# A change to a kernel

A Trainium2 kernel in raw Bass. Each change is traced through the code before it is run; then its result is given, and at the end why.

## The inputs

From the reference program:

~~~python
kernel_name = 'mk_macaron_d2_jaxref_r8_5c6e75'
~~~

The reference program's inputs, by name, type and shape:

~~~text
L0_attn_x: float32 [8, 512, 128]
L0_attn_A: float32 [32, 32]
L0_attn_Bm: float32 [32, 32]
L0_attn_C: float32 [128, 32]
L0_attn_D: float32 [128]
L0_attn_W_in: float32 [32, 128]
L0_attn_b_in: float32 [32]
L0_ffn_gate_w: float32 [8, 128]
L0_ffn_w1: float32 [8, 128, 512]
L0_ffn_b1: float32 [8, 512]
L0_ffn_w2: float32 [8, 512, 128]
L0_ffn_b2: float32 [8, 128]
L1_attn_w_qkv: float32 [128, 384]
L1_attn_w_out: float32 [128, 128]
L1_ffn_ln_gamma: float32 [128]
L1_ffn_ln_beta: float32 [128]
L1_ffn_mu: float32 [128, 16, 16]
L1_ffn_scale: float32 [1]
L1_ffn_w1: float32 [16, 128, 32]
L1_ffn_b1: float32 [16, 32]
L1_ffn_w2: float32 [16, 32, 128]
L1_ffn_b2: float32 [16, 128]
~~~

## The kernel

This version passes the check below. Parts that the changes do not touch are left out, as marked.

~~~python
from contextlib import ExitStack
import concourse.bass as bass
import numpy as np
from concourse import mybir
F32 = mybir.dt.float32
BF16 = mybir.dt.bfloat16
I32 = mybir.dt.int32
ALU = mybir.AluOpType
ACT = mybir.ActivationFunctionType
AX = mybir.AxisListType
P = 128
B, S, D = 8, 512, 128
T = B * S // P
TB = S // P
N = 32
NJ = P // N
LEVELS = 9
E, F = 8, 512
FC = F // P
ROWS = T + E - 1
# ... lines 21 to 25 left out
STACK = DH * len(Q_PART)
# ... lines 27 to 34 left out
C_ALL = C_ONE + 256
R_COS, R_SIN, R_MQ, R_MK, R_ALL = 0, S, 2 * S, 2 * S + P, 2 * S + 2 * P
def shape_constants():
# ... lines 38 to 40 left out
    c[:, C_EM:C_EM + E * T] = np.repeat(np.arange(E) - E, T)
# ... lines 42 to 65 left out
class Chain:
    def __init__(self, engine, sem, n=0):
        self.engine, self.sem, self.n = engine, sem, n
    def mark(self, instruction):
        instruction.then_inc(self.sem, 1)
        self.n += 1
    def sync(self):
        self.engine.wait_ge(self.sem, self.n)
    def __call__(self, instruction):
        self.mark(instruction)
        self.sync()
def build(nc, a, consts, rotary, out, xhat_dram, yrow_dram, stages="fsf"):
    ctx = ExitStack()
    with ctx:
        def sb(name, shape, dt=F32):
            return ctx.enter_context(nc.sbuf_tensor(name, shape, dt))
        def sem(name):
            return ctx.enter_context(nc.semaphore(name))
        psum = ctx.enter_context(nc.psum_tensor("psum", [P, 8 * 512], F32))
        bank = [psum[:, 512 * i:512 * i + 512] for i in range(8)]
        psum_pair = [psum[:, 1024 * i + 1024:1024 * i + 2048] for i in range(2)]
        x = sb("x", [P, T, D])
        cst = sb("cst", [P, C_ALL])
        ident = cst[:, C_ID:C_ID + P]
# ... lines 90 to 95 left out
        xh = sb("xh", [P, 8, D])
# ... lines 97 to 108 left out
        w1 = arena2[:, 0:4096].rearrange("p (e f) -> p e f", e=E)
        w2 = arena2[:, 4096:8192].rearrange("p (e c d) -> p e c d", e=E, c=FC)
        b1rows = arena2[:, 8192:10240].bitcast(BF16)
        b2rows = arena2[:, 10240:10752].bitcast(BF16)
# ... lines 113 to 115 left out
        gateT = sb("gateT", [P, E])
        gate_rows = arena4[0:E, 6400:6400 + D]
        r_log = carve(arena4, 0, (E, T))
        r_exp = carve(arena4, 256, (E, T))
        r_eq = carve(arena4, 512, (E, T))
        r_one = carve(arena4, 768, (E, T))
        r_onebf = carve(arena4, 5840, (E, T), BF16)
        r_tot = carve(arena4, 1024, (E, T))
        r_scan = carve(arena4, 1280, (E, T))
        r_t = carve(arena4, 1536, (8, T))
        r_e = sb("r_e", [P, 8, E])
        r_ti = sb("r_ti", [P, 3, T], I32)
        r_ei = sb("r_ei", [P, 2, E], I32)
        expert_cmp = carve(arena4, 5248, (ROWS, E))[0:1]
# ... lines 130 to 137 left out
        xg = carve(arena4, 1792, (AHEAD, D))
# ... lines 139 to 141 left out
        yg = carve(arena4, 4864, (3, D))
        yback = arena[:, 0:T * D].rearrange("p (t d) -> p t d", t=T)
        win_rows = arena3[0:N, 9600:9728]
        win_z = carve(arena3, 8448, (NJ, P))
        bm_rows = carve(arena3, 9472, (NJ, N))[0:N]
        bm_diag = arena3[:, 9216:9344]
        c_rows = carve(arena3, 9344, (NJ, N))
        c_diag = carve(arena3, 7936, (NJ, D))
        b_in = sb("b_in", [P, 1])
        d_rep = arena3[:, 9728:9856]
        a_pow = carve(arena3, 6144, (LEVELS, 64 + P))
        a_powT = carve(arena3, 8960, (2, P))
# ... lines 154 to 157 left out
        gamma = sb("gamma", [P, D])
        beta = sb("beta", [P, D])
        mscale = sb("mscale", [P, 1])
        mw1 = sb("mw1", [P, ME, MH])
        mw2 = sb("mw2", [P, MG, D])
        mb1 = sb("mb1", [P, MG])
        mb2 = sb("mb2", [P, 2, D])
        xn = carve(arena3, 0, (T, D))
        square = carve(arena4, 0, (8, D))
# ... lines 167 to 170 left out
        slot_in = carve(arena2, 10240, (2, D))
# ... lines 172 to 184 left out
        ident_bf = sb("ident_bf", [P, P], BF16)
        wqkv = sb("wqkv", [P, 3 * D])
        wqk = sb("wqk", [P, 4, P])
        wout = sb("wout", [P, D])
        q_stack = [carve(arena, 4096 * i, (H, S), BF16) for i in range(2)]
        k_stack = [carve(arena2, 4096 * i, (H, S), BF16) for i in range(2)]
        prob_e = [carve(arena3, TB * E_LEN * i, (TB, E_LEN)) for i in range(2)]
        v_aug = [carve(arena4, 2048 * i, (TB, H, 32)) for i in range(2)]
        o_t = [carve(arena4, 4096 + 2048 * i, (TB, S)) for i in range(2)]
        raw = sb("raw", [P, 2, S])
        rope = carve(arena2, 8192, (2, S))
        cut = sb("cut", [P, 2, 3, S], BF16)
        neg_m = sb("neg_m", [P, 2, TB, H])
        m_left = sb("m_left", [P, TB, DH])
        m_cut = sb("m_cut", [P, 2, TB, 3, H // 2], BF16)
        m_rows = carve(arena2, 10240, (2, S), BF16)[0:3 * H // 2]
        o_den = sb("o_den", [P, H])
        o_tok = carve(arena2, 9216, (TB, D))
        o_hd = arena2[:, 9728:9728 + S]
        attw_in, att_w = sem("attw_in"), sem("att_w")
        mixw_in, mix_set = sem("mixw_in"), [sem(f"mix_set{i}") for i in range(4)]
        x_in = [sem(f"x_in{i}") for i in range(4)]
        cst_in, w1_in, w2_in, bias_in, biasrow_in = (sem(n) for n in (
            "cst_in", "w1_in", "w2_in", "bias_in", "biasrow_in"))
# ... lines 209 to 215 stand in the diff
            if "a" in stages:
                sp.dma_start(rot[:], rotary).then_inc(attw_in, 16)
                sp.dma_start(wqkv[:], a["L1_attn_w_qkv"]).then_inc(attw_in, 16)
                sp.dma_start(wout[:], a["L1_attn_w_out"]).then_inc(attw_in, 16)
            if "m" in stages:
                sp.dma_start(mu[:], a["L1_ffn_mu"].rearrange("d e s -> d (e s)")).then_inc(mixw_in, 16)
                sp.dma_start(gamma[:], a["L1_ffn_ln_gamma"].partition_broadcast(P)).then_inc(mixw_in, 16)
                sp.dma_start(beta[:], a["L1_ffn_ln_beta"].partition_broadcast(P)).then_inc(mixw_in, 16)
                sp.dma_start(mscale[:], a["L1_ffn_scale"].partition_broadcast(P)).then_inc(mixw_in, 16)
                sp.dma_start(mw1[:], a["L1_ffn_w1"].rearrange("e d h -> d e h")).then_inc(mixw_in, 16)
                for q in range(MG):
                    sp.dma_start(mw2[MH * q:MH * q + MH], a["L1_ffn_w2"].rearrange("(g q) h d -> q h g d", q=MG)[q]).then_inc(mixw_in, 16)
                    sp.dma_start(mb1[MH * q:MH * q + MH], a["L1_ffn_b1"].rearrange("(g q) h -> q h g", q=MG)[q],
                                 allow_slow_non_contiguous=True).then_inc(mixw_in, 16)
                for e in range(ME):
                    h, r = e // 8, MS * (e % 8)
# ... lines 232 to 238 stand in the diff
                mix_loads(sp)
                return
            sp.dma_start(bsplit[:, 0, 0, :], a["L0_ffn_b1"].rearrange("e f -> (e f)").rearrange("(p i) -> p i", p=P)).then_inc(bias_in, 16)
# ... lines 242 to 253 stand in the diff
                for j in range(NJ):
                    act.dma_start(bm_rows[:, j, :], a["L0_attn_Bm"]).then_inc(scanw_in, 16)
                    act.dma_start(c_rows[:, j, :], a["L0_attn_C"]).then_inc(scanw_in, 16)
                    act.dma_start(b_in[N * j:N * j + N, :], a["L0_attn_b_in"].rearrange("(n o) -> n o", o=1)).then_inc(scanw_in, 16)
                act.dma_start(d_rep[:], a["L0_attn_D"].partition_broadcast(P)).then_inc(scanw_in, 16)
                act.wait_ge(zeroed, 1)
                for j in range(NJ):
# ... lines 261 to 274 stand in the diff
            nc.vector.tensor_copy(iota_bf[:], cst[:, C_IOTA:C_IOTA + P])
            nc.vector.memset(ones_bf[:], 1.0)
            chain(nc.vector.memset(ones3[:], 0.0))
            nc.vector.memset(ones3[0:3, :], 1.0).then_inc(bf_ready, 1)
            if "f" in stages:
                dve.wait_ge(bias_in, 32)
            for w, n in ((0, 32), (1, 8)) if "f" in stages else ():
                v, left = bsplit[:, w, 0, 0:n], bsplit[:, w, 1, 0:n]
                part = [bparts[:, w, r, 0:n] for r in range(3)]
                chain(nc.vector.tensor_copy(part[0], v))
                chain(nc.vector.tensor_tensor(left, v, part[0], ALU.subtract))
# ... lines 286 to 327 stand in the diff
        stats_chain = Chain(None, sem("stats_v"))
        taken = set()
        def stats_take(dve, n, g):
            if n == len(stages) or ("take", n, g) in taken:
                return
            taken.add(("take", n, g))
            stats_chain.engine = dve
            if n == 0:
                dve.wait_ge(x_in[g], 16)
            else:
                dve.wait_ge(x_done[n], GT * g + GT)
            for t in range(GT * g, GT * g + GT):
                nc.vector.bn_stats(half_stats[:, t, :], x[:, t, :]).then_inc(stat_sem, 1)
            dve.wait_ge(stat_sem, T * n + GT * g + GT)
            c = slice(GT * g, GT * g + GT)
            me, m2e, mo, m2o = (half_stats[:, c, k] for k in (1, 2, 4, 5))
            nc.vector.tensor_tensor(st[:, 2, c], me, mo, ALU.add)
            nc.vector.tensor_tensor(st[:, 3, c], me, mo, ALU.subtract)
            stats_chain(nc.vector.tensor_tensor(st[:, 4, c], m2e, m2o, ALU.add))
            nc.vector.tensor_scalar(mean[:, c], st[:, 2, c], 0.5, None, ALU.mult)
            stats_chain(nc.vector.scalar_tensor_tensor(st[:, 5, c], st[:, 3, c], float(P // 4), st[:, 3, c], ALU.mult, ALU.mult))
            stats_chain(nc.vector.tensor_tensor(st[:, 6, c], st[:, 4, c], st[:, 5, c], ALU.add))
            scale, shift = ((1.0 + EPS) / P, EPS * EPS) if stages[n] == "m" else (1.0 / P, EPS)
            nc.vector.tensor_scalar(st[:, 7, c], st[:, 6, c], scale, shift, ALU.mult, ALU.add).then_inc(var_sem, 1)
        def stats_root(act, n, g):
            if n == len(stages) or ("root", n, g) in taken:
                return
            taken.add(("root", n, g))
            c = slice(GT * g, GT * g + GT)
            act.wait_ge(var_sem, GROUPS * n + g + 1)
            nc.scalar.activation(st[:, 8, c], st[:, 7, c], ACT.Sqrt).then_inc(root_sem, 1)
        def stats_finish(dve, n, g):
            if n == len(stages) or ("finish", n, g) in taken:
                return
            taken.add(("finish", n, g))
            c = slice(GT * g, GT * g + GT)
# ... lines 364 to 372 left out
        def normalise_scalar(act, n, s, at, copy_to, stored=None, stored_at=None):
            def tiles(g):
                act.wait_ge(ready_sem, GROUPS * n + g + 1)
                for r in range(GT):
# ... lines 377 to 380 left out
                    t = slice(GT * g + r, GT * g + r + 1)
                    nc.scalar.activation(xh[:, r, :], x[:, GT * g + r, :], ACT.Identity, bias=shift_by[:, t],
                                         scale=rstd[:, t]).then_inc(s["normed"], 1)
                for h in range(2):
                    act.wait_ge(s["turned"], at["turned"] + GT * g + TB * h + TB)
                    nc.scalar.copy(xT[:, h, :], bank[h][:]).then_inc(s["xT_ready"], 1)
            stats_root(act, n, 0)
            for g in range(1, GROUPS):
                stats_root(act, n, g)
                tiles(g - 1)
            tiles(GROUPS - 1)
        FFN_COUNTS = dict(v=0, normed=T, turned=T, xT_ready=B, gated=B, log_ready=1, exp_ready=1,
                          one_ready=1, ranked=1, hot_ready=1, inverted=1, rows_ready=1, expert_ready=1, g_turned=ROWS,
                          xgT=ROWS, h_mm=ROWS, h_relu=ROWS, h_turned=ROWS, hT_ready=ROWS, y_mm=ROWS, y_ready=ROWS)
        RING_COUNTS = dict(stored=[16 * 4] * 2, gathered=[16 * len(range(i, ROWS, AHEAD)) for i in range(AHEAD)],
                           scattered=[16 * len(range(i, ROWS, 3)) for i in range(3)], back=[16] * 4)
        ffn_sems = {k: sem(f"f_{k}") for k in FFN_COUNTS}
        ffn_rings = {k: [sem(f"f_{k}{i}") for i in range(len(v))] for k, v in RING_COUNTS.items()}
        chains = {"f": 0, "m": 0}
        def ffn(n):
            s, at = ffn_sems, {k: v * stages[:n].count("f") for k, v in FFN_COUNTS.items()}
            stored, gathered, scattered, back = (ffn_rings[k] for k in RING_COUNTS)
            for k, counts in RING_COUNTS.items():
                at[k] = [v * stages[:n].count("f") for v in counts]
            def sync(sp):
                rows = xhat_dram.rearrange("(t p) d -> p t d", p=P)
                with sp.Fori(0, 4) as i:
# ... lines 408 to 413 stand in the diff
                    sp.dma_start(yback[:, 8 * q:8 * q + 8, :],
                                 yrow_dram.rearrange("(t p) d -> p t d", p=P)[:, 8 * q:8 * q + 8, :]).then_inc(back[q], 16)
            def vector(dve):
                chain = Chain(dve, s["v"], chains["f"])
                dve.wait_ge(s["gated"], at["gated"] + B)
                chain(nc.vector.tensor_copy(r_log[:], bank[2][:, 0:T * E].rearrange("p (t e) -> p e t", e=E)))
                by_token = lambda v: v.rearrange("p e t -> p t e")
                over_e = lambda v: v.unsqueeze(1).to_broadcast([P, E, T])
                over_t = lambda v: v.unsqueeze(2).to_broadcast([P, E, T])
                top, esum, prob, first, dest, lane, row = (r_t[:, k, :] for k in range(7))
                em = cst[:, C_EM:C_EM + E * T].rearrange("p (e t) -> p e t", e=E)
                chain(nc.vector.tensor_reduce(top, by_token(r_log[:]), AX.X, ALU.max))
                nc.vector.tensor_tensor(r_exp[:], r_log[:], over_e(top), ALU.subtract).then_inc(s["log_ready"], 1)
                chain(nc.vector.tensor_tensor(r_eq[:], r_log[:], over_e(top), ALU.is_equal))
                chain(nc.vector.tensor_tensor(r_scan[:], r_eq[:], em, ALU.mult))
                chain(nc.vector.tensor_reduce(first, by_token(r_scan[:]), AX.X, ALU.min))
                chain(nc.vector.tensor_tensor(r_one[:], em, over_e(first), ALU.is_equal))
                nc.vector.tensor_copy(r_onebf[:], r_one[:]).then_inc(s["one_ready"], 1)
                dve.wait_ge(s["exp_ready"], at["exp_ready"] + 1)
                chain(nc.vector.tensor_reduce(esum, by_token(r_log[:]), AX.X, ALU.add))
                chain(nc.vector.reciprocal(prob, esum))
                chain(nc.vector.tensor_scalar(prob, prob, 0.5, None, ALU.mult))
                dve.wait_ge(s["ranked"], at["ranked"] + 1)
                chain(nc.vector.tensor_copy(r_tot[:], bank[3][:, 256:512].rearrange("p (e t) -> p e t", e=E)))
                flat = lambda v: v.rearrange("p e t -> p (e t)")
                one = cst[:, C_ONE:C_ONE + 256]
# ... lines 440 to 445 left out
                nc.vector.tensor_tensor_scan(tiles_to, one[:, 0:E], tiles, 0.0, ALU.mult, ALU.add)
                chain(nc.vector.tensor_tensor_scan(cnt_to, one[:, 0:E], cnt, 0.0, ALU.mult, ALU.add))
# ... lines 448 to 464 left out
                ramp = cst[:, C_TILE:C_TILE + ROWS].unsqueeze(1).to_broadcast([P, T, ROWS])
                tcol = cst[:, C_TCOL:C_TCOL + T].unsqueeze(2).to_broadcast([P, T, ROWS])
                chain(nc.vector.tensor_tensor(tile_hot[:, 2], ramp, row.unsqueeze(2).to_broadcast([P, T, ROWS]), ALU.is_equal))
                nc.vector.tensor_tensor(tile_hot[:, 0], tile_hot[:, 2], tcol, ALU.mult)
                nc.vector.tensor_scalar(tile_hot[:, 1], tile_hot[:, 2], cst[:, C_P1:C_P1 + 1], None, ALU.mult).then_inc(s["hot_ready"], 1)
                ends = r_e[0:1, 2, :].unsqueeze(1).to_broadcast([1, ROWS, E])
                tile_no = cst[0:1, C_TILE:C_TILE + ROWS].unsqueeze(2).to_broadcast([1, ROWS, E])
                chain(nc.vector.tensor_tensor(expert_cmp[:], ends, tile_no, ALU.is_le))
                chain(nc.vector.tensor_reduce(expert_f[:], expert_cmp[:], AX.X, ALU.add))
                nc.vector.tensor_scalar(expert_of[:], expert_f[:], float(E - 1), None, ALU.min).then_inc(s["expert_ready"], 1)
# ... lines 475 to 483 left out
                    dve.wait_ge(s["h_turned"], at["h_turned"] + j + 1)
                    nc.vector.tensor_copy(hidT[:, k % 2].rearrange("p c m -> p (c m)"), bank[4 + k % 2][:]).then_inc(s["hT_ready"], 1)
                def result(j, k, used):
                    dve.wait_ge(s["y_mm"], at["y_mm"] + j + 1)
                    if later(used):
                        dve.wait_ge(scattered[k % 3], at["scattered"][k % 3] + used)
                    nc.vector.tensor_copy(yg[:, k % 3, :], bank[6 + k % 2][:, 0:D]).then_inc(s["y_ready"], 1)
                def six(i):
                    for k in range(6):
                        hidden(6 * i + k + 1, k + 1)
                        result(6 * i + k, k, 16 * (2 * i + k // 3))
                hidden(0, 0)
                peeled(dve, 0, 6, six)
                for j in range(36, ROWS):
                    if j + 1 < ROWS:
                        hidden(j + 1, j + 1)
                    result(j, j, 16 * (j // 3))
                for g in range(GROUPS):
                    dve.wait_ge(back[g], at["back"][g] + 16)
                    for t in range(GT * g, GT * g + GT):
                        nc.vector.scalar_tensor_tensor(x[:, t, :], yback[:, t, :], prob[:, t:t + 1], x[:, t, :],
                                                       ALU.mult, ALU.add).then_inc(x_done[n + 1], 1)
                    stats_after(dve, n + 1, g)
            def scalar(act):
# ... lines 508 to 513 stand in the diff
                def relu(j, k):
                    act.wait_ge(s["h_mm"], at["h_mm"] + j + 1)
                    nc.scalar.activation(hid[:, k % 2, :], bank[2 + k % 2][:], ACT.Relu).then_inc(s["h_relu"], 1)
                tokens(0, 0)
                with act.Fori(0, 6) as i:
                    for k in range(6):
                        tokens(6 * i + k + 1, k + 1)
                        relu(6 * i + k, k)
                for j in range(36, ROWS):
                    if j + 1 < ROWS:
                        tokens(j + 1, j + 1)
                    relu(j, j)
            def tensor(pe):
                if n == stages.index("f"):
                    pe.wait_ge(placed_w, 1)
                with pe.Fori(0, 4) as i:
                    for h in range(2):
                        for k in range(TB):
                            pe.wait_ge(s["normed"], at["normed"] + 8 * i + 4 * h + k + 1)
                            pe.transpose(bank[h][:, k * P:k * P + P], xh[:, 4 * h + k, :], ident).then_inc(s["turned"], 1)
                    for h in range(2):
                        pe.wait_ge(s["xT_ready"], at["xT_ready"] + 2 * i + h + 1)
                        for k in range(TB):
                            last = pe.matmul(bank[2][:, bass.ds((8 * i + 4 * h + k) * E, E)], xT[:, h, k * P:k * P + P],
                                             gateT[:], start=True, stop=True)
                        last.then_inc(s["gated"], 1)
                pe.wait_ge(bf_ready, 1)
                pe.wait_ge(s["one_ready"], at["one_ready"] + 1)
# ... lines 542 to 547 stand in the diff
                last.then_inc(s["inverted"], 1)
                pe.wait_ge(s["rows_ready"], at["rows_ready"] + 1)
                pe.wait_ge(s["expert_ready"], at["expert_ready"] + 1)
                pe.wait_ge(w1_in, 16)
                pe.wait_ge(w2_in, 16)
                pe.wait_ge(biasrow_in, 16 * 6)
                def turn_in(j, k, have):
                    pe.wait_ge(gathered[k % AHEAD], at["gathered"][k % AHEAD] + have)
                    pe.transpose(bank[k % 2][:, 0:P], xg[:, k % AHEAD, :], ident).then_inc(s["g_turned"], 1)
                def up(j, k):
                    e = pe.value_load(expert_of[0:1, bass.ds(j, 1)], min_val=0, max_val=E - 1)
                    pe.wait_ge(s["xgT"], at["xgT"] + j + 1)
                    pe.matmul(bank[2 + k % 2][:], ones3[:], b1rows[:, bass.ds(e * F, F)], start=True, stop=False)
                    pe.matmul(bank[2 + k % 2][:], xgT[:, k % 2, :], w1[:, bass.ds(e, 1), :], start=False, stop=True).then_inc(s["h_mm"], 1)
                def turn_hidden(j, k):
                    pe.wait_ge(s["h_relu"], at["h_relu"] + j + 1)
                    for c in range(FC):
                        last = pe.transpose(bank[4 + k % 2][:, c * P:c * P + P], hid[:, k % 2, c * P:c * P + P], ident)
                    last.then_inc(s["h_turned"], 1)
                def down(j, k):
                    e = pe.value_load(expert_of[0:1, bass.ds(j, 1)], min_val=0, max_val=E - 1)
                    pe.wait_ge(s["hT_ready"], at["hT_ready"] + j + 1)
                    if later(j):
                        pe.wait_ge(s["y_ready"], at["y_ready"] + j)
                    pe.matmul(bank[6 + k % 2][:, 0:D], ones3[:], b2rows[:, bass.ds(e * D, D)], start=True, stop=False)
                    for c in range(FC):
                        last = pe.matmul(bank[6 + k % 2][:, 0:D], hidT[:, k % 2, c, :], w2[:, bass.ds(e, 1), c, :],
# ... lines 575 to 612 left out
        def scan(n):
            s = {k: sem(f"s{n}_{k}") for k in (
                "v normed turned xT_ready u_mm u_kept ub_mm level_mm level_done d_added y_mm").split()}
            at = dict.fromkeys(s, 0)
            def vector(dve):
                chain = Chain(dve, s["v"])
# ... lines 619 to 621 left out
                for l in range(LEVELS):
# ... lines 623 to 635 left out
            def gpsimd(pool):
                pool.wait_ge(scanw_in, 16 * (2 + 3 * NJ))
                with pool.Fori(0, B) as b:
                    pool.wait_ge(s["normed"], TB * b + TB)
                    tiles = x[:, bass.ds(TB * b, TB), :]
                    pool.tensor_tensor(tiles, tiles, d_rep[:].unsqueeze(1).to_broadcast([P, TB, D]), ALU.add).then_inc(s["d_added"], 1)
            def scalar(act):
                normalise_scalar(act, n, s, at, xT)
                act.wait_ge(scanw_in, 16 * (2 + 3 * NJ))
# ... lines 645 to 647 left out
            def tensor(pe):
                for g in range(2):
                    with pe.Fori(0, 2) as i:
                        for h in range(2):
                            for k in range(TB):
                                pe.wait_ge(s["normed"], 16 * g + 8 * i + 4 * h + k + 1)
                                pe.transpose(bank[h][:, k * P:k * P + P], xh[:, 4 * h + k, :], ident).then_inc(s["turned"], 1)
                        for h in range(2):
                            pe.wait_ge(s["xT_ready"], 4 * g + 2 * i + h + 1)
                            for k in range(TB):
                                last = pe.matmul(bank[2 + g][:, bass.ds((2 * i + h) * P, P)], win_z[:, k, :],
                                                 xT[:, h, k * P:k * P + P], start=(k == 0), stop=(k == TB - 1))
                            last.then_inc(s["u_mm"], 1)
                for g in range(2):
                    pe.wait_ge(s["u_kept"], g + 1)
                    pe.matmul(bank[4 + g][:], bm_diag[:], half(u1, g), start=True, stop=True).then_inc(s["ub_mm"], 1)
                for l in range(LEVELS):
                    step = 1 << l
                    for g in range(2):
# ... lines 667 to 669 left out
                        if step < P:
                            pe.matmul(to[:, :, step:], a_pow[:, l, 64:], h[:, :, 0:P - step], start=True, stop=True)
                            last = pe.matmul(to[:, :, 0:step], a_pow[:, l, 32:160], h[:, :, P - step:], start=True, stop=True)
                        else:
                            shift = N * step // P
                            last = pe.matmul(to, a_pow[:, l, 64 - shift:192 - shift], h, start=True, stop=True)
                        last.then_inc(s["level_mm"], 1)
                for b in range(B):
                    if b == 0:
                        pe.wait_ge(s["level_done"], 2 * LEVELS + 1)
                    if b == 3:
                        pe.wait_ge(s["level_done"], 2 * LEVELS + 2)
                    if b >= 4:
                        pe.wait_ge(x_done[n + 1], TB * (b - 3))
                    pe.matmul(bank[4 + b % 4][:], state[:, b, :], c_diag[:].rearrange("p j d -> p (j d)"), start=True, stop=True).then_inc(s["y_mm"], 1)
# ... lines 685 to 690 left out
        mix_sems = {k: sem(f"m_{k}") for k in MIX_COUNTS}
# ... lines 692 to 699 left out
        def mix(n):
            s, at = mix_sems, {k: v * stages[:n].count("m") for k, v in MIX_COUNTS.items()}
            def vector(dve):
                chain = Chain(dve, s["v"], chains["m"])
                if n == stages.index("m"):
# ... lines 705 to 708 left out
                def unit_of(g):
                    c = slice(GT * g, GT * g + GT)
# ... lines 711 to 742 left out
                def keep_in(b):
                    dve.wait_ge(s["in_mm"], at["in_mm"] + b + 1)
                    dve.wait_ge(s["weights"], at["weights"] + b + 1)
                    for j in range(2):
                        nc.vector.tensor_scalar(slot_in[:, j, :], bank[1][:, j * D:j * D + D], inv_d[:, bass.ds(b, 1), j:j + 1], None,
# ... lines 748 to 766 left out
                for h in range(2):
                    for j in range(2):
                        dve.wait_ge(s["out_mm"], at["out_mm"] + 2 * h + j + 1)
                        nc.vector.tensor_tensor(slot_out[:, h, 4 * j:4 * j + 4, :], bank[2 + 2 * h + j][:].rearrange("p (b d) -> p b d", b=4),
                                                mb2[:, h, :].unsqueeze(1).to_broadcast([P, 4, D]), ALU.add).then_inc(s["out_kept"], 1)
                for b in range(B):
                    dve.wait_ge(s["y_mm"], at["y_mm"] + b + 1)
                    for k in range(TB):
                        t = TB * b + k
                        nc.vector.scalar_tensor_tensor(x[:, t, :], bank[Y_BANK[b % 4]][:, k * D:k * D + D], inv_c[:, t:t + 1], x[:, t, :],
# ... lines 777 to 780 left out
            def gpsimd(pool):
                def units(b):
# ... lines 783 to 785 left out
                    tiles = slice(TB * b, TB * b + TB)
                    if b >= 2:
                        pool.wait_ge(s["turned"], at["turned"] + TB * (b - 1))
                    pool.tensor_tensor(xh[:, TB * h:TB * h + TB, :], xn[:, tiles, :], st[:, 4, tiles].unsqueeze(2).to_broadcast([P, TB, D]),
# ... lines 790 to 793 left out
            def scalar(act):
                def squares(g):
# ... lines 796 to 800 left out
                    c = slice(GT * g, GT * g + GT)
                    nc.scalar.activation(st[:, 2, c], st[:, 5, c], ACT.Sqrt).then_inc(s["norm_sqrt"], 1)
                def copy_xT(b, h):
                    act.wait_ge(s["turned"], at["turned"] + TB * b + TB)
                    nc.scalar.copy(xT[:, h, :], bank[0][:]).then_inc(s["xT_ready"], 1)
# ... lines 806 to 816 left out
                def keep_c(b):
                    act.wait_ge(s["turn_c0"], at["turn_c0"] + b + 1)
                    nc.scalar.copy(combT[:, 0, bass.ds(b, 1), :], bank[6][:]).then_inc(s["kept_c0"], 1)
                def keep_d(b, h):
                    act.wait_ge(s["turn_d0"], at["turn_d0"] + b + 1)
                    nc.scalar.copy(disp[:, h, 0:2, :].rearrange("p k s -> p (k s)"), bank[6][:]).then_inc(s["kept_d0"], 1)
                def keep_slots(b):
                    act.wait_ge(s["in_turned"], at["in_turned"] + b + 1)
                    nc.scalar.copy(slotT[:, :, bass.ds(b, 1), :], bank[1][:, SLOTS:].rearrange("p (e s) -> p e s", e=ME)).then_inc(s["slotT"], 1)
# ... lines 826 to 835 left out
                if n == stages.index("m"):
# ... lines 837 to 852 left out
                for g in range(MG):
                    act.wait_ge(s["h_mm"], at["h_mm"] + g + 1)
                    for q in range(MG):
                        r = slice(MH * q, MH * q + MH)
                        nc.scalar.activation(hid_diag[r, g, :, q, :], bank[g % 2][r, 0:P].rearrange("p (b s) -> p b s", b=B), ACT.Gelu,
                                             bias=mb1[r, g:g + 1]).then_inc(s["h_gelu"], 1)
            def tensor(pe):
                if n == stages.index("m"):
                    pe.wait_ge(mix_set[0], 1)
                    pe.matmul(bank[0][:, 0:SLOTS], cst[:, C_ONE:C_ONE + P], mu_t[:, 0], start=True, stop=True).then_inc(mix_set[1], 1)
                    pe.wait_ge(mix_set[3], 1)
                def turn_tokens(b, h):
# ... lines 865 to 867 left out
                    for k in range(TB):
                        pe.transpose(bank[0][:, k * P:k * P + P], xh[:, TB * h + k, :], ident).then_inc(s["turned"], 1)
# ... lines 870 to 883 left out
                def turn_c(b, h):
                    pe.wait_ge(s["exp_c"], at["exp_c"] + TB * b + TB)
                    for j in range(2):
                        if later(b):
                            pe.wait_ge(s[f"kept_d{j}"], at[f"kept_d{j}"] + b)
                        for k in range(TB):
                            last = pe.transpose(bank[6 + j][:, k * P:k * P + P], comb[:, h, k, j * P:j * P + P], ident)
                        last.then_inc(s[f"turn_c{j}"], 1)
                def turn_d(b, h):
                    pe.wait_ge(s["exp_d"], at["exp_d"] + 2 * b + 2)
                    for m in range(2):
                        pe.wait_ge(s[f"kept_c{m}"], at[f"kept_c{m}"] + b + 1)
                        for k in range(2):
                            for j in range(2):
                                c = SLOTS * k + P * j
                                last = pe.transpose(bank[6 + m][:, c:c + P], disp_s[:, h, j, (2 * m + k) * P:(2 * m + k + 1) * P], ident)
                        last.then_inc(s[f"turn_d{m}"], 1)
                def slots_in(b, h):
                    for m in range(2):
                        pe.wait_ge(s[f"kept_d{m}"], at[f"kept_d{m}"] + b + 1)
                    for j in range(2):
                        for k in range(TB):
                            last = pe.matmul(bank[1][:, j * D:j * D + D], disp[:, h, k, j * P:j * P + P], xn[:, bass.ds(TB * b + k, 1), :],
                                             start=(k == 0), stop=(k == TB - 1))
                    last.then_inc(s["in_mm"], 1)
                def turn_slots(b):
# ... lines 910 to 912 left out
                    for j in range(2):
                        last = pe.transpose(bank[1][:, SLOTS + j * P:SLOTS + j * P + P], slot_in[:, j, :], ident)
# ... lines 915 to 947 left out
                for h in range(2):
                    pe.wait_ge(s["h_gelu"], at["h_gelu"] + MG * (2 * h + 2))
                    for j in range(2):
                        for b in range(4 * j, 4 * j + 4):
                            for g in (2 * h, 2 * h + 1):
                                r = 64 * (g % 2)
                                last = pe.matmul(bank[2 + 2 * h + j][r:r + 64, (b % 4) * D:(b % 4) * D + D],
# ... lines 955 to 957 left out
                for b in range(B):
                    if b >= 4:
                        pe.wait_ge(x_done[n + 1], TB * (b - 3))
                    for k in range(TB):
                        for j in range(2):
                            last = pe.matmul(bank[Y_BANK[b % 4]][:, k * D:k * D + D], combT[:, j, b, k * P:k * P + P], slot_out[:, j, b, :],
# ... lines 964 to 966 left out
        def attention(n):
            s = {k: sem(f"a{n}_{k}") for k in (
                "v normed misc_mm misc_read rope_v parts max_mm max_read exp_mm "
                "prob values sums_mm sums_read m_cut m_rows den set_up rope_read tick".split())}
            stack_in = [sem(f"a{n}_stack_in{i}") for i in range(2)]
            m_in = [sem(f"a{n}_m_in{i}") for i in range(2)]
# ... lines 973 to 1022 left out
            def tensor(pe):
                pe.wait_ge(att_w, 1)
                def step_(i, par, step, m):
# ... lines 1026 to 1029 left out
                    if step == "xt":
                        for k in range(TB):
                            pe.wait_ge(s["normed"], TB * (i + 1) + k + 1)
                            last = pe.transpose(to[:, k * P:k * P + P], xh[:, 4 * nxt + k, :], ident)
                    elif step[0] == "p":
                        last = pe.matmul(to[:], wqk[:, int(step[1]), :], xT[:, nxt, :], start=True, stop=True)
                    elif step == "v":
                        for k in range(TB):
                            last = pe.matmul(to[:, k * P:k * P + P], xT[:, par, k * P:k * P + P], wqkv[:, 2 * D:], start=True, stop=True)
# ... lines 1039 to 1044 left out
                    elif step[0] == "n":
                        pe.wait_ge(s["sums_read"], TB * (i - 1))
                        k = int(step[1])
                        for g in range(TB):
                            last = pe.transpose(to[:, g * P:g * P + P], o_t[par][:, g, k * P:k * P + P], ident)
                    elif step == "to":
                        for k in range(TB):
                            last = pe.transpose(to[:, k * P:k * P + P], o_tok[:, k, :], ident)
# ... lines 1053 to 1070 left out
                def exponents(i, par, hh, which):
                    prev = 1 - par
                    rows = STACK + 3
                    if hh % HALF == 0:
                        pe.wait_ge(m_in[hh // HALF], 16 * i)
                    for kind, h, u in UNITS[hh][which:which + 1]:
# ... lines 1077 to 1080 left out
                        for head, k, to in (((h, 0, bank[b0][:]), (h, 1, bank[b0 + 1][:, 0:3 * P]), (h, 3, bank[b0 + 1][:, 3 * P:])) if kind == "a"
                                            else ((h - 1, 2, bank[b0][:, 0:2 * P]), (h, 2, bank[b0][:, 2 * P:]))):
                            pe.matmul(to, k_stack[prev][0:rows, head, k * P:k * P + P], q_stack[prev][0:rows, head, k * P:], start=True, stop=False)
# ... lines 1084 to 1109 left out
            def vector(dve):
                chain = Chain(dve, s["v"])
                if n == stages.index("a"):
                    dve.wait_ge(attw_in, 48)
                    nc.vector.tensor_copy(ident_bf[:], ident)
                    nc.vector.tensor_copy(mask_q[:], rot[:, R_MQ:R_MQ + P])
                    nc.vector.tensor_copy(mask_k[:], rot[:, R_MK:R_MK + P])
                    for m in range(2):
                        w = wqkv[:, m * D:m * D + D].rearrange("p (a h d) -> p a d h", a=2, d=DH)
                        to = [wqk[:, 2 * m + r, :].rearrange("p (a d h) -> p a d h", a=2, d=DH) for r in range(2)]
                        lo, hi = slice(0, DH // 2), slice(DH // 2, DH)
# ... lines 1121 to 1125 left out
                def body(i, par):
                    for hh in range(H):
                        if maxing(i):
# ... lines 1129 to 1135 left out
                            if hh % HALF == HALF - 1:
# ... lines 1137 to 1148 left out
                                dve.sem_inc(s["m_cut"], 1)
                        for step, m in odd_jobs(i, hh):
                            if step[0] == "m":
# ... lines 1152 to 1158 left out
                                dve.sem_inc(s["misc_read"], 1)
# ... lines 1160 to 1168 left out
                            elif step == "wo":
# ... lines 1170 to 1173 left out
                                dve.sem_inc(s["misc_read"], 1)
# ... lines 1175 to 1203 left out
            def scalar(act):
# ... lines 1205 to 1207 left out
                def body(i, par):
# ... lines 1209 to 1212 left out
                    for hh in range(H):
# ... lines 1214 to 1235 left out
                        for b, g, number in groups(i, hh):
                            vpar = par if g == 3 else 1 - par
                            act.wait_ge(s["sums_mm"], number + 1)
                            nc.scalar.copy(o_t[vpar][:, g, :], bank[6][:]).then_inc(s["sums_read"], 1)
                        for step, m in odd_jobs(i, hh):
                            if step == "xt":
                                act.wait_ge(s["misc_mm"], m + 1)
                                nc.scalar.copy(xT[:, nxt, :], bank[7][:]).then_inc(s["misc_read"], 1)
                            elif step[0] == "p":
# ... lines 1245 to 1248 left out
                                nc.scalar.copy(raw[:, r % 2, :], bank[7][:]).then_inc(s["misc_read"], 1)
                            elif step == "v":
                                act.wait_ge(s["misc_mm"], m + 1)
                                act.wait_ge(s["set_up"], 6)
                                nc.scalar.copy(v_aug[par][:, :, :, 0:DH], bank[7][:].rearrange("p (k h d) -> p k h d", k=TB, h=H)).then_inc(s["values"], 1)
                                act.wait_ge(s["values"], i + 1)
                                act.sem_inc(s["misc_read"], 1)
                            elif step == "to":
                                act.wait_ge(s["misc_mm"], m + 1)
                                nc.scalar.copy(o_hd[:], bank[7][:]).then_inc(s["misc_read"], 1)
                turns(act, body)
            def gpsimd(pool):
                if n and stages[n - 1] == "m":
                    pool.wait_ge(mix_sems["h_mm"], MG * stages[:n].count("m"))
                elif n:
                    pool.wait_ge(x_done[n], T)
                pool.wait_ge(zeroed, 2)
                setup = Chain(pool, s["set_up"])
# ... lines 1267 to 1277 left out
            def rotate(pool, issue, b):
                for m in range(2):
# ... lines 1280 to 1287 left out
                    pool.sem_inc(s["rope_read"], 1)
# ... lines 1289 to 1293 left out
                    pool.sem_inc(s["tick"], 1)
# ... lines 1295 to 1298 left out
                    pool.sem_inc(s["tick"], 1)
# ... lines 1300 to 1303 left out
                pool.sem_inc(s["parts"], 1)
# ... lines 1305 to 1321 left out
                    if maxing(i):
                        maximum(i, par, 0)
                    if active(i, "xt"):
                        for half in range(2):
                            stack(i + 1, 1 - par, half)
                turns(sp, body)
            return dict(sync=sync, vector=vector, scalar=scalar, tensor=tensor, gpsimd=gpsimd)
        kinds = {"f": ffn, "s": scan, "m": mix, "a": attention}
        parts = [kinds[k](n) for n, k in enumerate(stages)]
        block = ctx.enter_context(nc.Block())
        @block.sync
        def _(sp):
            load_sync(sp)
            for part in parts:
                part["sync"](sp)
            to = out.rearrange("b (k p) d -> p (b k) d", p=P)
            for g in range(GROUPS):
                sp.wait_ge(x_done[len(stages)], GT * g + GT)
                sp.dma_start(to[:, GT * g:GT * g + GT, :], x[:, GT * g:GT * g + GT, :]).then_inc(stored_out, 16)
            sp.wait_ge(stored_out, 16 * GROUPS)
        @block.scalar
        def _(act):
            load_scalar(act)
            for part in parts:
# ... lines 1346 to 1354 stand in the diff
        def _(pool):
            setup_gpsimd(pool)
            for part in parts:
                part["gpsimd"](pool)
        @block.tensor
        def _(pe):
            setup_tensor(pe)
            for part in parts:
                part["tensor"](pe)
STAGES = "fsfmam"
def kernel(**inputs):
    import concourse.bacc as bacc
    from concourse.bass_utils import run_bass_kernel_spmd
    nc = bacc.Bacc("TRN2", target_bir_lowering=False, num_devices=1)
    arrays = {f"in_{k}": np.ascontiguousarray(v) for k, v in inputs.items()}
    arrays["in_consts"] = shape_constants()
    arrays["in_rotary"] = rotary_constants()
    ap = {k: nc.dram_tensor(k, v.shape, F32, kind="ExternalInput").ap() for k, v in arrays.items()}
    out = nc.dram_tensor("out", (B, S, D), F32, kind="ExternalOutput").ap()
    xhat_dram = nc.dram_tensor("xhat_rows", (B * S, D), F32).ap()
    yrow_dram = nc.dram_tensor("result_rows", (B * S, D), F32).ap()
    build(nc, {k[3:]: v for k, v in ap.items()}, ap["in_consts"], ap["in_rotary"], out, xhat_dram, yrow_dram, STAGES)
    return run_bass_kernel_spmd(nc, [arrays], core_ids=[0]).results[0]["out"]
~~~

## The check

Each version is built for the chip and then run in the instruction-level simulator with its race detector on. The run must end, and the outputs must be finite and agree with the reference within bounds. A version can fail by a data race, a semaphore race, a deadlock, NaN or inf, wrong values, a read of memory that it has not written, or a refusal by the build. The simulator fills memory that was never written with NaN and refuses most reads of bytes that still belong to an earlier tile.

## Change 1, to the kernel above

~~~diff
--- before.py
+++ after.py
@@ -209,7 +209,7 @@
         gate_in, scanw_in, a_in = sem("gate_in"), sem("scanw_in"), sem("a_in")
         bf_ready, zeroed, bias_cut, turned_w, placed_w = (sem(n) for n in (
             "bf_ready", "zeroed", "bias_cut", "turned_w", "placed_w"))
-        pow_mm, pow_kept = sem("pow_mm"), sem("pow_kept")
+        pow_mm, pow_kept, scan_kept = sem("pow_mm"), sem("pow_kept"), sem("scan_kept")
         stored_out, rows_zeroed = sem("stored_out"), sem("rows_zeroed")
         x_done = [sem(f"x_done{i}") for i in range(len(stages) + 1)]
         def mix_loads(sp):
@@ -232,7 +232,6 @@
                     sp.dma_start(mb2[r:r + MS, h, :], a["L1_ffn_b2"][e].partition_broadcast(MS)).then_inc(mixw_in, 16)
         def load_sync(sp):
             xin = a["L0_attn_x"].rearrange("b (k p) d -> p (b k) d", p=P)
-            sp.dma_start(cst[:], consts).then_inc(cst_in, 16)
             for i in range(4):
                 sp.dma_start(x[:, 8 * i:8 * i + 8, :], xin[:, 8 * i:8 * i + 8, :]).then_inc(x_in[i], 16)
             if "f" not in stages:
@@ -242,12 +241,14 @@
             sp.dma_start(bsplit[:, 1, 0, 0:8], a["L0_ffn_b2"].rearrange("e f -> (e f)").rearrange("(p i) -> p i", p=P)).then_inc(bias_in, 16)
             mix_loads(sp)
             sp.dma_start(w1[:], a["L0_ffn_w1"].rearrange("e d f -> d e f")).then_inc(w1_in, 16)
+        def bias_rows(sp):
             sp.wait_ge(bias_cut, 1)
             sp.wait_ge(rows_zeroed, 2)
             for r in range(3):
                 sp.dma_start(b1rows[r:r + 1, :], bparts[:, 0, r, :]).then_inc(biasrow_in, 16)
                 sp.dma_start(b2rows[r:r + 1, :], bparts[:, 1, r, 0:8]).then_inc(biasrow_in, 16)
         def load_scalar(act):
+            act.dma_start(cst[:], consts).then_inc(cst_in, 16)
             act.dma_start(gate_rows[:], a["L0_ffn_gate_w"]).then_inc(gate_in, 16)
             if "s" in stages:
                 act.dma_start(win_rows[:], a["L0_attn_W_in"]).then_inc(scanw_in, 16)
@@ -261,14 +262,16 @@
                     act.dma_start(a_pow[N * j:N * j + N, 0, 64 + N * j:64 + N * j + N], a["L0_attn_A"]).then_inc(a_in, 16)
             if "f" in stages:
                 act.dma_start(w2[:], a["L0_ffn_w2"].rearrange("e (c f) d -> f e c d", f=P)).then_inc(w2_in, 16)
+            act.wait_ge(turned_w, 1)
+            nc.scalar.copy(gateT[:], bank[0][:, 0:E]).then_inc(placed_w, 1)
         def setup_gpsimd(pool):
-            if "f" in stages:
-                pool.memset(b1rows[:], 0.0).then_inc(rows_zeroed, 1)
-                pool.memset(b2rows[:], 0.0).then_inc(rows_zeroed, 1)
             pool.memset(a_pow[:], 0.0).then_inc(zeroed, 1)
             pool.memset(win_z[:], 0.0)
             pool.memset(bm_diag[:], 0.0)
             pool.memset(c_diag[:], 0.0).then_inc(zeroed, 1)
+            if "f" in stages:
+                pool.memset(b1rows[:], 0.0).then_inc(rows_zeroed, 1)
+                pool.memset(b2rows[:], 0.0).then_inc(rows_zeroed, 1)
         def setup_vector(dve, chain):
             dve.wait_ge(cst_in, 16)
             nc.vector.tensor_copy(tri[:], cst[:, C_TRI:C_TRI + P])
@@ -286,42 +289,41 @@
                 chain(nc.vector.tensor_copy(part[1], left))
                 chain(nc.vector.tensor_tensor(part[2], left, part[1], ALU.subtract))
             dve.sem_inc(bias_cut, 1)
-            dve.wait_ge(turned_w, 1)
-            chain(nc.vector.tensor_copy(gateT[:], bank[0][:, 0:E]))
-            dve.sem_inc(placed_w, 1)
-            if "s" in stages:
-                dve.wait_ge(zeroed, 2)
-                dve.wait_ge(turned_w, 2)
-                for j in range(NJ):
-                    rows, cols = slice(N * j, N * j + N), slice(N * j, N * j + N)
-                    chain(nc.vector.tensor_copy(win_z[:, j, cols], bank[1][:, 0:N]))
-                    chain(nc.vector.tensor_copy(bm_diag[rows, cols], bank[1][rows, 128:128 + N]))
-                    chain(nc.vector.tensor_copy(c_diag[rows, j, :], bank[1][rows, 256:256 + D]))
-                chain(nc.vector.tensor_copy(a_powT[:, 0, :], bank[1][:, 384:512]))
-                dve.sem_inc(placed_w, 1)
-                for l in range(1, LEVELS):
-                    dve.wait_ge(pow_mm, l)
-                    chain(nc.vector.tensor_copy(a_pow[:, l, 64:], bank[2 + l % 2][:, 0:P]))
-                    chain(nc.vector.tensor_copy(a_powT[:, l % 2, :], bank[2 + l % 2][:, P:2 * P]))
-                    dve.sem_inc(pow_kept, 1)
+        def scan_setup_scalar(act):
+            keep = Chain(act, scan_kept)
+            act.wait_ge(zeroed, 2)
+            act.wait_ge(turned_w, 2)
+            for j in range(NJ):
+                rows = cols = slice(N * j, N * j + N)
+                keep.mark(nc.scalar.copy(win_z[:, j, cols], bank[4][:, 0:N]))
+                keep.mark(nc.scalar.copy(bm_diag[rows, cols], bank[4][rows, 128:128 + N]))
+                keep.mark(nc.scalar.copy(c_diag[rows, j, :], bank[4][rows, 256:256 + D]))
+            keep(nc.scalar.copy(a_powT[:, 0, :], bank[4][:, 384:512]))
+            act.sem_inc(placed_w, 1)
+            for l in range(1, LEVELS):
+                act.wait_ge(pow_mm, l)
+                keep.mark(nc.scalar.copy(a_pow[:, l, 64:], bank[5 + l % 2][:, 0:P]))
+                keep(nc.scalar.copy(a_powT[:, l % 2, :], bank[5 + l % 2][:, P:2 * P]))
+                act.sem_inc(pow_kept, 1)
         def setup_tensor(pe):
             pe.wait_ge(cst_in, 16)
             pe.wait_ge(gate_in, 16)
             pe.transpose(bank[0][:, 0:E], gate_rows[:], ident[0:E, 0:E]).then_inc(turned_w, 1)
-            if "s" in stages:
-                pe.wait_ge(scanw_in, 16 * (2 + 3 * NJ))
-                pe.wait_ge(a_in, 16 * NJ)
-                pe.transpose(bank[1][:, 0:N], win_rows[:], ident[0:N, 0:N])
-                pe.transpose(bank[1][:, 128:128 + N], bm_rows[:].rearrange("m j n -> m (j n)"), ident[0:N, 0:N])
-                pe.transpose(bank[1][:, 256:256 + D], c_rows[:].rearrange("m j n -> m (j n)"), ident)
-                pe.transpose(bank[1][:, 384:512], a_pow[:, 0, 64:], ident).then_inc(turned_w, 1)
-                pe.wait_ge(placed_w, 2)
-                for l in range(1, LEVELS):
-                    if l > 1:
-                        pe.wait_ge(pow_kept, l - 1)
-                    last, lastT = a_pow[:, l - 1, 64:], a_powT[:, (l - 1) % 2, :]
-                    pe.matmul(bank[2 + l % 2][:, 0:P], lastT, last, start=True, stop=True)
-                    pe.matmul(bank[2 + l % 2][:, P:2 * P], last, lastT, start=True, stop=True).then_inc(pow_mm, 1)
+        def scan_setup_tensor(pe):
+            pe.wait_ge(scanw_in, 16 * (2 + 3 * NJ))
+            pe.wait_ge(a_in, 16 * NJ)
+            pe.transpose(bank[4][:, 0:N], win_rows[:], ident[0:N, 0:N])
+            pe.transpose(bank[4][:, 128:128 + N], bm_rows[:].rearrange("m j n -> m (j n)"), ident[0:N, 0:N])
+            pe.transpose(bank[4][:, 256:256 + D], c_rows[:].rearrange("m j n -> m (j n)"), ident)
+            pe.transpose(bank[4][:, 384:512], a_pow[:, 0, 64:], ident).then_inc(turned_w, 1)
+            pe.wait_ge(placed_w, 2)
+            for l in range(1, LEVELS):
+                if l > 1:
+                    pe.wait_ge(pow_kept, l - 1)
+                last, lastT = a_pow[:, l - 1, 64:], a_powT[:, (l - 1) % 2, :]
+                pe.matmul(bank[5 + l % 2][:, 0:P], lastT, last, start=True, stop=True)
+                pe.matmul(bank[5 + l % 2][:, P:2 * P], last, lastT, start=True, stop=True).then_inc(pow_mm, 1)
+            pe.wait_ge(pow_kept, LEVELS - 1)
         GT = 8
         GROUPS = T // GT
         stat_sem, var_sem, root_sem, ready_sem = sem("stat"), sem("var"), sem("root"), sem("ready")
@@ -408,6 +410,8 @@
                     for h in range(2):
                         sp.wait_ge(s["normed"], at["normed"] + 8 * i + 4 * h + 4)
                         sp.dma_start(rows[:, bass.ds(8 * i + 4 * h, 4), :], xh[:, 4 * h:4 * h + 4, :]).then_inc(stored[h], 16)
+                if n == stages.index("f"):
+                    bias_rows(sp)
                 for q in range(3):
                     sp.wait_ge(scattered[q], at["scattered"][q] + 16 * (ROWS // 3))
                 for q in range(4):
@@ -508,6 +512,8 @@
                 normalise_scalar(act, n, s, at, xT, stored, at["stored"])
                 act.wait_ge(s["one_ready"], at["one_ready"] + 1)
                 nc.scalar.activation(r_log[:], r_exp[:], ACT.Exp).then_inc(s["exp_ready"], 1)
+                if n == 0 and "s" in stages:
+                    scan_setup_scalar(act)
                 def tokens(j, k):
                     act.wait_ge(s["g_turned"], at["g_turned"] + j + 1)
                     nc.scalar.copy(xgT[:, k % 2, :], bank[k % 2][:, 0:P]).then_inc(s["xgT"], 1)
@@ -542,6 +548,8 @@
                 one_hot = r_onebf[:].rearrange("p e t -> p (e t)")
                 pe.matmul(bank[3][:, 0:256], tri[:], one_hot, start=True, stop=True)
                 pe.matmul(bank[3][:, 256:512], ones_bf[:], one_hot, start=True, stop=True).then_inc(s["ranked"], 1)
+                if n == 0 and "s" in stages:
+                    scan_setup_tensor(pe)
                 pe.wait_ge(s["hot_ready"], at["hot_ready"] + 1)
                 for t in range(T):
                     last = pe.matmul(bank[2][:, 0:2 * ROWS], lane_hot[:, t, :], tile_hot[:, 0:2, t, :], start=(t == 0), stop=(t == T - 1))
@@ -1346,9 +1354,9 @@
                 part["scalar"](act)
         @block.vector
         def _(dve):
-            setup_vector(dve, Chain(dve, sem("setup_v")))
             for g in range(GROUPS):
                 stats_after(dve, 0, g)
+            setup_vector(dve, Chain(dve, sem("setup_v")))
             for part in parts:
                 part["vector"](dve)
         @block.gpsimd
~~~

### Trace

1. The diff in order.
- New semaphore `scan_kept`.
- The `cst` load moves from sp to the head of `load_scalar`; `cst_in` stays.
- The b1rows/b2rows DMAs leave `load_sync` for `bias_rows(sp)`, called in the first ffn's sync after the xh stores.
- `load_scalar` gains the `gateT` copy from bank 0, with `placed_w` +1.
- The Pool memsets are reordered: a_pow, win_z, bm_diag, c_diag, then b1rows, b2rows.
- The placement of win_z, bm_diag, c_diag, a_powT and the a_pow levels goes from Vector to Scalar (`scan_setup_scalar`), called after Exp in ffn 0.
- The matching PE code becomes `scan_setup_tensor`, after the ranked matmul. Banks 1, 2 and 3 become 4, 5 and 6.
- Vector runs `stats_after` before `setup_vector`.

2. Does anyone read `cst` before it lands? `act.dma_start(cst[:], consts).then_inc(cst_in, 16)` is the only writer. Setup on PE waits `cst_in` 16 before it uses `ident`; setup on Vector waits it before `tri`. The moved stats code on Vector reads `x`, `half_stats` and `st` in the printed lines. `stats_finish` is partly left out (364 to 372), so its operands cannot be seen there. The printed readers are closed by those two waits.

3. Can Scalar's new wait in `load_scalar` stop the start? `act.wait_ge(turned_w, 1)` needs PE's gate transpose, which needs `cst_in` and `gate_in`. Both DMAs are issued first on Scalar, ahead of every wait. The earlier `act.wait_ge(zeroed, 1)` needs Pool's first memset, which waits on nothing printed. So `placed_w` reaches 1 with no help from Vector. Bank 0 is next written by x transposes, after `pe.wait_ge(placed_w, 1)`. `gateT` is read by PE after that same wait.

4. Vector's new order: do the stats need something that now comes later? `stats_take(0, g)` waits `x_in[g]`, and `var_sem` goes to 1, 2, 3, 4. Scalar runs root 0, root 1, tiles 0, root 2 and so on. Tiles 0 need `ready_sem` 1 and the PE turns; the turns need `ident`, xh and `placed_w` 1. Reuse of xh needs the sync stores (lines 377 to 380 are left out), and `load_sync` now has no printed wait, so sync reaches the stores directly. The gate matmuls need `gateT`, placed by Scalar beforehand. No edge leads back to `setup_vector`, so the order of stats and setup closes no cycle.

5. After its 16 `normed`-gated passes are issued (4 trips, 2 halves, last wait 8*3+4+4=32), does sync block in `bias_rows`? It waits `bias_cut` 1 and `rows_zeroed` 2. Vector raises the first after stats and the bias cutting (`bias_in` 32 comes from two sp DMAs issued in `load_sync`). Pool raises the second before any ffn work. Neither depends on sync's later code. Then six DMAs give `biasrow_in` 96, matching PE's `16 * 6`. PE waits that before `up`, so the first read of b1rows follows both the zeroing and the rows. The call is guarded by `n == stages.index("f")`, that is n=0; ffn n=2 does not repeat it.

6. Are `bparts` bytes overwritten before the later DMAs read them? `bparts` is declared in left-out lines. Its printed writes are the setup chain, each followed by a wait, before `bias_cut`. In the old order too the DMAs had no printed edge to Vector's routing writes in ffn 0; the deciding layout is not printed.

7. The cycle between Scalar and PE in the moved scan setup. PE issues the ranked matmul, then waits `scanw_in` 16*(2+12)=224 and `a_in` 64. `load_scalar` issues win_rows, 4×3 loads and d_rep: 14 DMAs, 224. PE transposes into bank 4, raises `turned_w` to 2, and waits `placed_w` 2. Scalar passes `one_ready`, Exp, `zeroed` 2, then `turned_w` 2. `one_ready` comes from Vector before it waits on `exp_ready` or `ranked`, and PE needs the same `one_ready` for ranked. Nobody waits for Vector inside this section, so it runs to the end.

8. Counts on `scan_kept`: four trips of three marks give 12, the a_powT copy 13, wait 13, then `placed_w` 2. Level 1 raises it to 15 and waits; level 4 to 21; level 8 to 29. `pow_kept` then goes 1 to 8. PE at l=1 has no `pow_kept` wait but has `placed_w` 2; at l=5 it waits 4; at l=8 it waits 7. The final `pe.wait_ge(pow_kept, LEVELS - 1)` is 8. All match.

9. Slots. At l, PE reads a_powT slot (l-1)%2 and a_pow level l-1, both kept and waited for. Scalar at l overwrites slot l%2, last read by the matmul of l-1; `pow_mm` l sits on the second matmul of l, and the Trainium skill's TensorE page says matmuls complete in program order. The bank is 5+l%2: l=1 bank 6, l=2 bank 5, l=3 bank 6. PE's rewrite of bank 6 at l=3 waits `pow_kept` 2, after Scalar's read at l=1.

10. Can another engine be in banks 4 to 6 meanwhile? The PSUM page makes any two engines in one bank and quadrant a collision. At this point of ffn 0 Vector reads bank 3 for `r_tot` (after `ranked`) and took bank 2 earlier. Gate and x turns used 0, 1, 2. `hidden` and `result` in Vector wait for `h_turned` and `y_mm`, which PE raises only after the `pow_kept` 8 wait. Bank 4 is read last by Scalar before `placed_w` 2. The two sets stay apart.

11. Operands. Scalar copies from PSUM into SBUF fp32, at partition starts 0, 32, 64, 96; legal. Each of `win_z`, `bm_diag`, `c_diag` was memset by Pool, with `zeroed` 2 on c_diag. The win_z and bm_diag memsets carry no increment of their own. The GPSIMD page says each core serves its own 16 partitions of every instruction, so a core finishing its share of c_diag has gone through its earlier shares. Memsets and the final increment keep their relative order; the later writer alone changed engine.

12. Are the scratch inputs still alive in the later slot? win_rows (9600 to 9728), bm_rows (9472), c_rows (9344) and a_powT (8960 to 9216) sit in arena3 between win_z, bm_diag and d_rep, which must survive ffn 0 anyway. Vector writes `tile_hot` and `lane_hot` at the same time as this setup, and their places are in left-out lines 130 to 137. Everything printed for ffn in carved form lies in arena4, so no printed overlap exists. This is the weakest closed point.

13. Does the scan stage see the new placements? PE reads win_z, bm_diag, c_diag and a_pow there, after its own waits on `placed_w` 2 and `pow_kept` 8. The printed Pool scan code reads `d_rep` after `scanw_in` 224.

14. Weighing: counts agree, no wait is orphaned by a removed block, the new PSUM banks are empty until the final wait, and each new read has its writer ordered. The riskiest new access is Scalar's use of banks 4, 5 and 6 inside ffn 0, closed by `pe.wait_ge(pow_kept, LEVELS - 1)`. What remains is hidden aliasing in arena3 and of `bparts`. The forecast is a pass.

Verdict before the run: it passes the check (chance of passing: 84 in 100).

### Result

The version passed the check.

## Why change 1 passed

A near version deadlocked:

~~~text
DeadlockException: Deadlock detected!
simulate(): machine quiescent with 23 timeline(s) still parked — deadlock:
  core 0 I-2449: parked on SemWait { wait: SyncWait { sync_type: semaphore, id: 138, ant_name: Some("root"), wait_mode: sem_ge_imm, wait_value: Some(4), wait_reg: None }, receive_overhead_ns: 7 }
  core 0 I-448: parked on SemWait { wait: SyncWait { sync_type: semaphore, id: 162, ant_name: Some("f_stored0"), wait_mode: sem_ge_imm, wait_value: Some(16), wait_reg: None }, receive_overhead_ns: 8 }
[cut]
~~~

From that version to this one:

~~~diff
--- before.py
+++ after.py
@@ -242,4 +242,5 @@
             mix_loads(sp)
             sp.dma_start(w1[:], a["L0_ffn_w1"].rearrange("e d f -> d e f")).then_inc(w1_in, 16)
+        def bias_rows(sp):
             sp.wait_ge(bias_cut, 1)
             sp.wait_ge(rows_zeroed, 2)
@@ -410,4 +411,6 @@
                         sp.wait_ge(s["normed"], at["normed"] + 8 * i + 4 * h + 4)
                         sp.dma_start(rows[:, bass.ds(8 * i + 4 * h, 4), :], xh[:, 4 * h:4 * h + 4, :]).then_inc(stored[h], 16)
+                if n == stages.index("f"):
+                    bias_rows(sp)
                 for q in range(3):
                     sp.wait_ge(scattered[q], at["scattered"][q] + 16 * (ROWS // 3))
~~~

The fragile place is Vector's new order: `stats_after(dve, 0, g)` for every group now runs before `setup_vector`, so `bias_cut` comes only after all four groups of statistics. In the near version, the waits on `bias_cut` and `rows_zeroed` still stood at the end of `load_sync`, ahead of the `xh` stores.

The message names two parked waits. `root` at 4 fits Vector's statistics waiting for the fourth group. `f_stored0` at 16 fits Scalar, in `tiles(1)`, waiting to reuse the first half of `xh`. Scalar issues `stats_root` for group 3 only after `tiles(1)`. The store that raises `f_stored0` belongs to sp, which was, likely, parked on `bias_cut`; that line of the message is cut. `bias_cut` waits for Vector to finish the statistics, which closes the cycle.

Here `bias_rows(sp)` is called after the `Fori` loop of stores. Sync therefore frees `xh` first, Scalar reaches the fourth root, and Vector goes on to `bias_cut`. In the passing kernel the same waits in `load_sync` were safe because `setup_vector` ran before the statistics. The rule is from the code: a wait must not precede, on its own queue, work that its setter needs. Not run: the version on a chip.

The trace in hindsight. The forecast was right. Steps 4 and 5 decided it: "sync reaches the stores directly" and "Neither depends on sync's later code" close the cycle that the near version shows, though step 14 ranks the bank use as the riskiest place.

Step 5 is false in "its 16 `normed`-gated passes": 4 trips of 2 halves make 8. The last wait, 32, is right.

Step 4 rested on left-out lines for the reuse wait on `xh`; the message's `f_stored0` at 16 fits that wait. Steps 2, 6 and 12 rested on left-out lines for `stats_finish`, `bparts` and `tile_hot`. The simulator pass settles those doubts for this run only, not for a chip.

To carry over. When work on one engine is moved ahead of the step that raises a semaphore, follow every queue that waits on that semaphore and check that nothing queued behind the wait is needed, through buffer reuse, by the moved work.
